# A change to a kernel

A Trainium2 kernel in raw Bass. Each change is traced through the code before it is run; then its result is given, and at the end why.

## The kernel

This version passes the check below. Parts that the changes do not touch are left out, as marked.

~~~python
from contextlib import ExitStack
import numpy as np
import concourse.bass as bass
from concourse import mybir
F32 = mybir.dt.float32
BF16 = mybir.dt.bfloat16
U32 = mybir.dt.uint32
ACT = mybir.ActivationFunctionType
ALU = mybir.AluOpType
AX_X = mybir.AxisListType.X
P = 128
SEQS = 4
T = 1024
CH = 512
CHUNKS = T // CH
ALL = SEQS * T
# ... lines 17 to 19 left out
def done(t):
    return t + 1 + PRIME
def freed(t):
    return t - 1 + PRIME
# ... lines 24 to 35 left out
def semaphores(ctx, nc, stage, names):
    made = [nc.alloc_semaphore(f"{stage}_{n}") for n in names.split()]
    ctx.callback(nc.clear_and_free_semaphores, made)
    return made
def load_constants(nc, mem, dram):
    with ExitStack() as ctx:
        (loaded,) = semaphores(ctx, nc, "init", "loaded")
        block = ctx.enter_context(nc.Block())
        @block.sync
        def _(sp):
            n = 0
            for name in ("centre", "mean", "ident"):
                sp.dma_start(mem[name][:], dram[name]).then_inc(loaded, 16)
                n += 16
            sp.wait_ge(loaded, n)
def layer_norm(nc, mem, name, source, into, shifted=False, rms_into=None, loads=(), arriving=None):
# ... lines 52 to 57 left out
    with ExitStack() as ctx:
        def sb(what, shape):
            return ctx.enter_context(nc.sbuf_tensor(f"{name}_{what}", shape, F32))
# ... lines 61 to 65 left out
        bank = [ctx.enter_context(nc.psum_tensor(f"{name}_bank{n}", [P, CH], F32)) for n in range(8)]
        loaded, moved, centred, squared, variance, logged, rooted, through = semaphores(
# ... lines 68 to 70 left out
        if loads:
            @block.sync
            def _(sp):
# ... lines 74 to 78 left out
                for to, of in loads:
                    sp.dma_start(to, of).then_inc(loaded, 16)
                sp.wait_ge(loaded, 16 * len(loads))
                if arriving is not None:
                    for n in arrived:
                        sp.wait_ge(n, 16 * (ALL // CH // AHEAD))
# ... lines 85 to 152 left out
def min_gru(nc, mem, dram):
    x = mem["x"]
    LAYERS = ((0, 0), (1, 2))
    with ExitStack() as ctx:
        def sb(name, shape, dt=F32):
            return ctx.enter_context(nc.sbuf_tensor(f"gru_{name}", shape, dt))
# ... lines 159 to 163 left out
        cand, update, keep, gate, value, scan, mix = (
            sb(name, [P, 2, 2, CH]) for name in "cand update keep gate value scan mix".split())
        bank = [[ctx.enter_context(nc.psum_tensor(f"gru_bank{layer}{g}", [P, CH], F32)) for g in range(3)]
                for layer in range(2)]
# ... lines 168 to 176 left out
        def _(pe):
            prime(pe, "gates")
            def step(b, k, live):
                for layer, lag in LAYERS:
                    if live(lag):
# ... lines 182 to 184 left out
                        pe.wait_ge(s["fed"][layer], freed(t + 1))
                        pe.wait_ge(s["keep"][layer], freed(t + 1))
# ... lines 187 to 192 left out
        def _(act):
            prime(act, "cand update gate keep")
            def step(b, k, live):
                for layer, lag in LAYERS:
                    if live(lag):
                        t = b * 2 + k - lag
                        act.wait_ge(s["gates"][layer], done(t))
                        act.wait_ge(s["h"][layer], freed(t))
# ... lines 201 to 206 left out
        def _(pool):
            prime(pool, "off")
            pool.sem_inc(x_done, PRIME)
            def step(b, k, live):
                if live(3):
                    t = b * 2 + k - 3
                    pool.wait_ge(s["h"][1], done(t))
                    nc.gpsimd.tensor_tensor(x[:, cols(t)], x[:, cols(t)], mix[:, 1, 1 - k], ALU.add
                                            ).then_inc(x_done, 1)
                for layer, lag in LAYERS:
                    if live(lag):
                        t = b * 2 + k - lag
                        pool.wait_ge(s["scan"][layer], done(t))
                        if layer == 0:
                            pool.wait_ge(s["h"][0], freed(t))
                        else:
                            pool.wait_ge(x_done, freed(t))
# ... lines 224 to 227 left out
        def _(dve):
            prime(dve, "low fed value scan gated h")
            def step(b, k, live):
                scanned = [(layer, b * 2 + k - lag) for layer, lag in LAYERS if live(lag)]
                def feed(layer, t):
# ... lines 233 to 236 left out
                    nc.vector.scalar_tensor_tensor(value[:, layer, k], bank[layer][0][:], 0.0, cand[:, layer, k],
                                                   ALU.max, ALU.add).then_inc(s["fed"][layer], 1)
# ... lines 239 to 241 left out
                for layer, t in mixed:
                    dve.wait_ge(s["off"][layer], done(t))
                    dve.wait_ge(s["keep"][layer], done(t))
                    nc.vector.tensor_tensor(mix[:, layer, 1 - k], mix[:, layer, 1 - k], keep[:, layer, 1 - k],
                                            ALU.mult).then_inc(s["gated"][layer], 1)
                for layer, t in mixed:
                    dve.wait_ge(s["gated"][layer], done(t))
                    to = h[1][:, cols(t)] if layer == 0 else mix[:, 1, 1 - k]
                    nc.vector.tensor_tensor(to, mix[:, layer, 1 - k], h[layer][:, cols(t)], ALU.add
# ... lines 251 to 253 left out
                for layer, t in scanned:
                    dve.wait_ge(s["fed"][layer], done(t))
                    dve.wait_ge(s["update"][layer], done(t))
                    nc.vector.tensor_tensor(value[:, layer, k], value[:, layer, k], update[:, layer, k], ALU.mult
                                            ).then_inc(s["value"][layer], 1)
                for layer, t in scanned:
                    dve.wait_ge(s["value"][layer], done(t))
                    dve.wait_ge(s["gate"][layer], done(t))
                    dve.wait_ge(s["off"][layer], freed(t))
                    start = 0.0 if k == 0 else scan[:, layer, 0, CH - 1:CH]
                    if k == 1:
                        dve.wait_ge(s["scan"][layer], freed(t + 1))
                    nc.vector.tensor_tensor_scan(scan[:, layer, k], gate[:, layer, k], value[:, layer, k], start,
                                                 ALU.mult, ALU.add).then_inc(s["scan"][layer], 1)
            steps(dve, step, CHUNKS, 3)
MOE = ("experts_ready cleared_tile cleared logits biased best "
       "same preferred first chosen turned rows "
       "ranked totals totals_copied running ahead further blocks ends base based slot own_slot slots expert_no clipped "
       "block_expert scattered spare owned emptied loaded0 loaded1 columns_turned columns picked up act down out stored0 stored1 "
       "back added")
E = 8
PARTS = 4
TOKEN_TILES = ALL // P
GROUP = 4
PAIRS = -(-(TOKEN_TILES + E - 1) // (2 * GROUP))
BLOCKS = PAIRS * 2 * GROUP
ROW = P + 1
def experts(nc, mem, dram):
    x, mean, ident = mem["x"], mem["mean"], mem["ident"]
    with ExitStack() as ctx:
        def sb(name, shape, dt=F32):
            return ctx.enter_context(nc.sbuf_tensor(f"moe_{name}", shape, dt))
        normed = sb("normed", [P, ALL])
        router = sb("router", [P, E])
        router_b = sb("router_b", [P, E])
        order = sb("order", [P, E])
        before = sb("before", [P, P])
        index = sb("index", [P, BLOCKS])
        going = sb("going", [P, E * TOKEN_TILES])
# ... lines 293 to 299 stand in the diff
        layer_norm(nc, mem, "moe_norm", x, normed, loads=[
            (router[:], dram["router_w"]), (router_b[:], dram["router_b"].partition_broadcast(P)),
            (order[:], dram["order"].partition_broadcast(P)), (before[:], dram["before"]),
            (numbers[:], dram["numbers"]),
# ... lines 304 to 310 stand in the diff
        rows = sb("rows", [P, TOKEN_TILES, ROW])
        total = sb("total", [P, E, TOKEN_TILES])
        running = sb("running", [P, E, TOKEN_TILES])
        ahead = sb("ahead", [P, E, TOKEN_TILES])
        further = sb("further", [P, E, TOKEN_TILES])
        blocks = sb("blocks", [P, E])
        ends = sb("ends", [P, E])
        base = sb("base", [P, E])
        own_slot = sb("own_slot", [P, TOKEN_TILES])
        slots = sb("slots", [P, TOKEN_TILES], U32)
        passed = sb("passed", [1, BLOCKS, E])
        expert_no = sb("expert_no", [1, BLOCKS])
        block_expert = sb("block_expert", [1, BLOCKS], U32)
        slot_rows = sb("slot_rows", [P, 2, GROUP, ROW])
        columns = sb("columns", [P, 2, GROUP * P])
# ... lines 326 to 332 stand in the diff
        from_experts = nc.dram_tensor("moe_from_experts", (ALL + BLOCKS * P, P), F32, kind="Internal").ap()
        bank = [ctx.enter_context(nc.psum_tensor(f"moe_bank{n}", [P, CH], F32)) for n in range(8)]
        s = dict(zip(MOE.split(), semaphores(ctx, nc, "moe", MOE)))
        loaded, stored = (s["loaded0"], s["loaded1"]), (s["stored0"], s["stored1"])
        (expert_weights,) = semaphores(ctx, nc, "moe", "expert_weights")
        returned = semaphores(ctx, nc, "moe", " ".join(f"returned{n}" for n in range(2 * SEQS)))
        block = ctx.enter_context(nc.Block())
        def group_of(scratch, n):
            return scratch[n * GROUP * P:(n + 1) * GROUP * P].rearrange("(j p) d -> p j d", p=P)
        @block.sync
        def _(sp):
# ... lines 344 to 350 stand in the diff
                            dram["moe_w2"][e].rearrange("(c p) n -> p c n", p=P))]
            for to, of in loads:
                sp.dma_start(to, of).then_inc(expert_weights, 16)
            sp.wait_ge(expert_weights, 16 * len(loads))
            sp.sem_inc(s["experts_ready"], 1)
            sp.wait_ge(s["scattered"], 16 * TOKEN_TILES)
            for n in range(2 * PAIRS):
                if n >= 2:
                    sp.wait_ge(s["columns_turned"], n - 1 + PRIME)
                    sp.wait_ge(s["owned"], n - 1)
                sp.dma_start(slot_rows[:, n % 2], group_of(to_experts, n)).then_inc(loaded[n % 2], 16)
            for n in range(2):
                sp.wait_ge(stored[n], 16 * GROUP * PAIRS)
            for t in range(2 * SEQS):
                sp.dma_start(rows[:, 4 * t:4 * t + 4, 0:P],
                             from_experts[t * CH:(t + 1) * CH].rearrange("(j p) d -> p j d", p=P)
# ... lines 367 to 370 left out
        def _(pe):
            for name in "logits turned columns_turned up down".split():
                pe.sem_inc(s[name], PRIME)
            for t in range(2 * SEQS):
                k = t % 2
                if t >= 2:
                    pe.wait_ge(s["biased"], freed(t))
# ... lines 378 to 381 left out
                if t >= 2:
                    pe.wait_ge(s["rows"], freed(t))
# ... lines 384 to 387 left out
            pe.wait_ge(s["chosen"], done(2 * SEQS - 1))
            everyone = chosen[:].rearrange("p t e -> p (t e)")
# ... lines 390 to 394 left out
            with pe.Fori(0, PAIRS) as b:
                for g in range(2):
                    n = b * 2 + g
                    pe.wait_ge(loaded[g], b * 16 + 16)
                    pe.wait_ge(s["columns"], freed(n))
                    for j in range(GROUP):
                        last = nc.tensor.transpose(bank[g][:, j * P:(j + 1) * P], slot_rows[:, g, j, 0:P], ident[:])
                    last.then_inc(s["columns_turned"], 1)
                for m in range(2 * GROUP + 1):
                    if m < 2 * GROUP:
                        i = b * 2 * GROUP + m
                        g, j = divmod(m, GROUP)
                        if j == 0:
                            pe.wait_ge(s["columns"], done(b * 2 + g))
                        pe.wait_ge(s["picked"], done(i))
                        pe.wait_ge(s["act"], freed(i))
                        for c in range(PARTS):
                            last = nc.tensor.matmul(bank[2 + m % 2][:, c * P:(c + 1) * P],
                                                    w1_now[:, m % 4, c * P:(c + 1) * P],
                                                    columns[:, g, j * P:(j + 1) * P], start=True, stop=True)
                        last.then_inc(s["up"], 1)
                    if m >= 1:
                        i = b * 2 * GROUP + m - 1
                        g, j = divmod(m - 1, GROUP)
                        if j == 0:
                            pe.wait_ge(s["out"], freed(b * 2 + g))
# ... lines 421 to 430 stand in the diff
                    pe.wait_ge(s["added"], t - 1)
                for j in range(4):
                    last = nc.tensor.transpose(bank[6 + t % 2][:, j * P:(j + 1) * P], rows[:, 4 * t + j, 0:P],
                                               ident[:])
# ... lines 435 to 449 stand in the diff
                for m in range(2 * GROUP):
                    i = b * 2 * GROUP + m
                    act.wait_ge(s["up"], done(i))
                    act.wait_ge(s["down"], freed(i))
                    for c in range(PARTS):
# ... lines 455 to 463 stand in the diff
            pool.wait_ge(s["slots"], 1)
            pool.wait_ge(s["cleared"], 16 * 2 * PAIRS)
            pool.wait_ge(s["rows"], done(2 * SEQS - 1))
            for n in range(TOKEN_TILES):
                nc.gpsimd.indirect_dma_start(to_experts, bass.IndirectOffsetOnAxis(slots[:, n:n + 1], 0),
                                             rows[:, n], None).then_inc(s["scattered"], 16)
            pool.wait_ge(s["scattered"], 16 * TOKEN_TILES)
            for n in range(BLOCKS):
                g, j = divmod(n, GROUP)
                if j == 0:
                    pool.wait_ge(s["owned"], g + 1)
                    pool.wait_ge(s["out"], g + 1 + PRIME)
                nc.gpsimd.indirect_dma_start(from_experts, bass.IndirectOffsetOnAxis(owners[:, n:n + 1], 0),
                                             out_rows[:, g % 2, j], None).then_inc(stored[g % 2], 16)
                if j == GROUP - 1 and g >= 1:
                    pool.wait_ge(stored[(g - 1) % 2], 16 * GROUP * ((g - 1) // 2 + 1))
                    pool.sem_inc(s["emptied"], 1)
            for n in range(2):
# ... lines 482 to 490 stand in the diff
            nc.vector.tensor_copy(rows[:, :, P], numbers[:, 0:TOKEN_TILES])
            nc.vector.tensor_scalar(slots_before[:], index[:], float(P), None, ALU.mult)
            with dve.Fori(0, SEQS) as b:
                for k in range(2):
                    t = b * 2 + k
                    dve.wait_ge(s["logits"], done(t))
                    dve.wait_ge(s["chosen"], freed(t))
                    nc.vector.tensor_tensor(logits[:, k], bank[4 + k][:, 0:4 * E].rearrange("p (j e) -> p j e", e=E),
                                            router_b[:].unsqueeze(1).broadcast_to([P, 4, E]), ALU.add
                                            ).then_inc(s["biased"], 1)
                for k in range(2):
                    t = b * 2 + k
                    dve.wait_ge(s["biased"], done(t))
                    nc.vector.tensor_reduce(best[:, k], logits[:, k], AX_X, ALU.max).then_inc(s["best"], 1)
                for k in range(2):
                    t = b * 2 + k
                    dve.wait_ge(s["best"], done(t))
                    nc.vector.tensor_tensor(logits[:, k], logits[:, k], best[:, k].unsqueeze(2).broadcast_to([P, 4, E]),
                                            ALU.is_equal).then_inc(s["same"], 1)
                for k in range(2):
                    t = b * 2 + k
                    dve.wait_ge(s["same"], done(t))
                    nc.vector.tensor_tensor(logits[:, k], logits[:, k],
                                            order[:].unsqueeze(1).broadcast_to([P, 4, E]), ALU.mult
                                            ).then_inc(s["preferred"], 1)
                for k in range(2):
                    t = b * 2 + k
                    dve.wait_ge(s["preferred"], done(t))
                    nc.vector.tensor_reduce(best[:, k], logits[:, k], AX_X, ALU.max).then_inc(s["first"], 1)
                for k in range(2):
                    t = b * 2 + k
                    dve.wait_ge(s["first"], done(t))
                    nc.vector.tensor_tensor(chosen[:, bass.ds(t * 4, 4)], logits[:, k],
                                            best[:, k].unsqueeze(2).broadcast_to([P, 4, E]), ALU.is_equal
                                            ).then_inc(s["chosen"], 1)
                for k in range(2):
                    t = b * 2 + k
                    dve.wait_ge(s["turned"], done(t))
                    nc.vector.tensor_scalar(rows[:, bass.ds(t * 4, 4), 0:P],
                                            bank[6 + k][:].rearrange("p (j d) -> p j d", j=4), 1.0, None, ALU.mult
                                            ).then_inc(s["rows"], 1)
# ... lines 532 to 538 left out
            nc.vector.tensor_tensor_scan(flat(running), going[:], flat(total), 0.0, ALU.mult, ALU.add
# ... lines 540 to 546 left out
            nc.vector.tensor_reduce(blocks[:], further[:], AX_X, ALU.add).then_inc(s["blocks"], 1)
            dve.wait_ge(s["blocks"], 1)
            nc.vector.tensor_tensor_scan(ends[:], going[:, 1:1 + E], blocks[:], 0.0, ALU.mult, ALU.add
# ... lines 550 to 554 left out
            nc.vector.tensor_tensor(ahead[:], ahead[:], base[:].unsqueeze(2).broadcast_to([P, E, TOKEN_TILES]),
                                    ALU.add).then_inc(s["based"], 1)
            dve.wait_ge(s["based"], 1)
            dve.wait_ge(s["ranked"], 1)
            nc.vector.scalar_tensor_tensor(ahead[:], ahead[:], float(P), by_expert(bank[0][:, 0:TOKEN_TILES * E]),
                                           ALU.mult, ALU.add).then_inc(s["slot"], 1)
            dve.wait_ge(s["slot"], 1)
            nc.vector.tensor_tensor(ahead[:], ahead[:], chosen[:].rearrange("p t e -> p e t"), ALU.mult
                                    ).then_inc(s["slot"], 1)
            dve.wait_ge(s["slot"], 2)
            nc.vector.tensor_reduce(own_slot[:], ahead[:].rearrange("p e t -> p t e"), AX_X, ALU.add
                                    ).then_inc(s["own_slot"], 1)
            dve.wait_ge(s["own_slot"], 1)
            nc.vector.tensor_copy(slots[:], own_slot[:]).then_inc(s["slots"], 1)
            nc.vector.tensor_tensor(passed[:], index[0:1].unsqueeze(2).broadcast_to([1, BLOCKS, E]),
                                    ends[0:1].unsqueeze(1).broadcast_to([1, BLOCKS, E]), ALU.is_ge
                                    ).then_inc(s["expert_no"], 1)
            dve.wait_ge(s["expert_no"], 1)
            nc.vector.tensor_reduce(expert_no[:], passed[:], AX_X, ALU.add).then_inc(s["expert_no"], 1)
            dve.wait_ge(s["expert_no"], 2)
            nc.vector.tensor_scalar(expert_no[:], expert_no[:], float(E - 1), None, ALU.min
                                    ).then_inc(s["clipped"], 1)
            dve.wait_ge(s["clipped"], 1)
# ... lines 578 to 603 stand in the diff
                                        ALU.add).then_inc(s["added"], 1)
SSM = ("folded zeroed decay decay_ready uz raw tap z conv0 conv1 "
       "conv u dbc dt_low hi rest1 mid rest2 parts dtraw size small over dtlog dt")
SCAN = ("dtu b c b_all c_all da0 da1 dbu state0 state1 carried seen seen_apart y gated out branch "
        "weights fc3 fc1_folded squared power logged rstd normed joined up hidden0 half hidden1 down x "
        "centred spread_squared variance spread_logged rooted ready operands")
STATES = 16
CHUNK_STEPS = STATES
ALL_STEPS = 2 * SEQS * STATES
POST = STATES + 4
LAST_STEP = POST + (2 * SEQS - 1) * STATES + 15
APART = (3, 7, 11, 15)
def up_to(n, each=1):
    return (n + 1) * each
def apart_through(i):
    return i // STATES * len(APART) + sum(n <= i % STATES for n in APART)
# ... lines 620 to 623 left out
def home(ctx, nc):
    return {name: ctx.enter_context(nc.sbuf_tensor(f"home_{name}", [P, 2, ALL], F32)) for name in ("dt", "u", "z")}
def mamba(nc, mem, dram):
# ... lines 627 to 630 left out
    with ExitStack() as ctx:
        def sb(name, shape, dt=F32):
            return ctx.enter_context(nc.sbuf_tensor(f"ssm_{name}", shape, dt))
# ... lines 634 to 639 left out
        pick = sb("pick", [P, 2 * STATES, P], BF16)
# ... lines 641 to 648 left out
        layer_norm(nc, mem, "ssm_norm", mem["x"], branch, rms_into=x0, loads=[(in_w, dram["in_w"])] + [(to[:], dram[name]) for to, name in (
            (dbc_w, "dbc_w"), (out_w, "out_w"), (pick, "pick"), (rms_w, "rms1"),
            (conv_w, "conv_w"), (conv_b, "conv_b"), (dt_b, "dt_b"), (skip, "skip"), (a_log, "a_log"))]
            + [(dt_w[32:40], dram["dt_w"])])
# ... lines 653 to 657 left out
        parts = sb("parts", [P, ALL], BF16)
# ... lines 659 to 671 left out
        bank = [ctx.enter_context(nc.psum_tensor(f"ssm_bank{n}", [P, CH], F32)) for n in range(8)]
        s = dict(zip(SSM.split(), semaphores(ctx, nc, "ssm", SSM)))
        r = dict(zip(SCAN.split(), semaphores(ctx, nc, "scan", SCAN)))
        block = ctx.enter_context(nc.Block())
        def posted(i, at):
            t, phase = divmod(i - POST - at, STATES)
# ... lines 678 to 681 left out
        def _(sp):
            for to, name in ((fc1, "fc1"), (fc2, "fc2"), (rms2, "rms2"), (mlp_b, "mlp_b")):
                sp.dma_start(to[:], dram[name]).then_inc(r["weights"], 16)
            sp.wait_ge(s["dbc"], done(2 * SEQS - 1))
            sp.dma_start(fc3[:], dram["fc3"]).then_inc(r["fc3"], 16)
# ... lines 687 to 689 left out
            loads = attend_loads(mem, dram, 0) + attend_loads(mem, dram, 1)
            for to, of in loads:
                sp.dma_start(to, of).then_inc(r["operands"], 16)
            sp.wait_ge(r["operands"], 16 * len(loads))
        @block.tensor
        def _(pe):
# ... lines 696 to 698 left out
            with pe.Fori(0, SEQS) as b:
                for k in range(2):
                    t = b * 2 + k
                    pe.wait_ge(s["z"], freed(t))
# ... lines 703 to 708 left out
            with pe.Fori(0, SEQS) as b:
                for k in range(2):
                    t = b * 2 + k
                    pe.wait_ge(s["rest1"], freed(t))
# ... lines 713 to 716 left out
                for k in range(2):
                    t = b * 2 + k
                    pe.wait_ge(s["dt_low"], done(t))
                    pe.wait_ge(s["over"], freed(t))
# ... lines 721 to 726 left out
            for i in range(LAST_STEP + 1):
# ... lines 728 to 774 left out
                if t is not None:
# ... lines 776 to 779 left out
                    for m, to in enumerate((W0, W1)):
                        nc.tensor.matmul(bank[to][:], fc1[:, m], chunk_of(dt[:, 0], t), start=True, stop=True
                                         ).then_inc(r["up"], 1)
# ... lines 783 to 791 left out
                if t is not None:
# ... lines 793 to 798 left out
                    last.then_inc(r["down"], 1)
# ... lines 800 to 810 left out
        def _(act):
# ... lines 812 to 817 left out
            def step(b, k, live):
                t = b * 2 + k
                if live(0):
                    act.wait_ge(s["uz"], done(t))
                    act.wait_ge(s["conv"], freed(t))
                    act.wait_ge(s["raw"], freed(t + 1))
# ... lines 824 to 828 left out
                    act.wait_ge(s["u"], freed(t))
# ... lines 830 to 844 left out
            with act.Fori(0, SEQS) as b:
                for k in range(2):
                    t = b * 2 + k
                    act.wait_ge(s["dbc"], done(t))
                    act.wait_ge(s["dtraw"], freed(t))
                    nc.scalar.activation(dt_low[:, k], bank[k][32:64, :], ACT.Copy).then_inc(s["dt_low"], 1)
                    nc.scalar.activation(parts[:, cols(t)], bank[k][:], ACT.Copy).then_inc(s["hi"], 1)
                for k in range(2):
                    t = b * 2 + k
                    act.wait_ge(s["dtraw"], done(t))
                    act.wait_ge(s["dt"], freed(t))
# ... lines 856 to 871 left out
            for i in range(LAST_STEP + 1):
# ... lines 873 to 879 left out
                if real(i):
# ... lines 881 to 883 left out
                    nc.scalar.activation(b_all[:, i % 2], bank[B0][:], ACT.Copy).then_inc(r["b_all"], 1)
                if real(i - 3) and (i - 3) % STATES in APART:
# ... lines 886 to 888 left out
                    nc.scalar.activation(c_all[:], bank[C0][:], ACT.Copy).then_inc(r["c_all"], 1)
# ... lines 890 to 904 left out
                if t is not None:
                    for m, of in enumerate((W0, W1)):
                        act.wait_ge(r["up"], 2 * t + m + 1)
# ... lines 908 to 925 left out
        def _(pool):
# ... lines 927 to 937 left out
            def increments(t):
                if t >= 2:
                    pool.wait_ge(r["dbu"], up_to((t - 1) * STATES - 1))
                nc.gpsimd.tensor_tensor(dtu[:, t % 2], dt[:, :, t * CH:(t + 1) * CH], u[:, :, t * CH:(t + 1) * CH],
                                        ALU.mult).then_inc(r["dtu"], 1)
# ... lines 943 to 971 left out
        def _(dve):
# ... lines 973 to 977 left out
            nc.vector.tensor_scalar(in_w, in_w, rms_w[:, 0:1], None, ALU.mult).then_inc(s["folded"], 1)
            dve.wait_ge(r["weights"], 64)
            nc.vector.tensor_scalar(fc1[:], fc1[:], rms2[:, 0:1], None, ALU.mult).then_inc(r["fc1_folded"], 1)
            dve.wait_ge(s["decay"], 1)
            nc.vector.tensor_scalar(decay[:], decay[:], -1.0, None, ALU.mult).then_inc(s["decay_ready"], 1)
# ... lines 983 to 995 left out
            with dve.Fori(0, SEQS) as b:
                for k in range(2):
# ... lines 998 to 1002 left out
                    nc.vector.tensor_scalar(parts[64:128, cols(t)], rest[64:128, k], 1.0, None, ALU.mult).then_inc(s["mid"], 1)
# ... lines 1004 to 1007 left out
                    nc.vector.tensor_scalar(parts[96:128, cols(t)], rest[96:128, k], 1.0, None, ALU.mult).then_inc(s["parts"], 1)
# ... lines 1009 to 1015 left out
            for i in range(LAST_STEP + 1):
# ... lines 1017 to 1034 left out
                if t is not None:
                    dve.wait_ge(r["down"], up_to(t))
                    dve.wait_ge(r["joined"], up_to(t))
                    nc.vector.scalar_tensor_tensor(chunk_of(x, t), bank[W0][:], mlp_b[:, 4:5], chunk_of(x, t),
                                                   ALU.add, ALU.add).then_inc(r["x"], 1)
# ... lines 1040 to 1061 left out
                if real(j) and j % STATES not in APART:
# ... lines 1063 to 1066 left out
                    nc.vector.tensor_tensor(seen[:, j % 2], state[:, j % RING],
                                            bank[C0][:].unsqueeze(1).broadcast_to([P, 2, CH]),
                                            ALU.mult).then_inc(r["seen"], 1)
HEADS = 8
HEAD = 64
WINDOW = 64
INNER = HEADS * HEAD
TILE = 128
TILES = T // TILE
HID = 341
HID_PARTS = [(0, 128), (128, 128), (256, 85)]
# ... lines 1078 to 1082 left out
LAYER_CHUNKS = ALL // CH
# ... lines 1084 to 1088 left out
TURNED = 3
def attend_operands(ctx, nc, mem):
    def sb(name, shape, dt=F32):
        return ctx.enter_context(nc.sbuf_tensor(f"ffn_{name}", shape, dt))
# ... lines 1093 to 1114 left out
        "b1": sb("b1", [P, LAYERS, 2, PARTS_OF_HID]),
        "b2": sb("b2", [P, LAYERS]),
    }
def attend_loads(mem, dram, layer):
    loads = [(mem["wqkv"][layer], dram["wqkv"][layer]),
# ... lines 1120 to 1126 left out
    for c, (first, size) in enumerate(HID_PARTS):
# ... lines 1128 to 1131 left out
        for to, of in ((0, 32), (32, 0)):
# ... lines 1133 to 1138 left out
def ffn(nc, mem, dram):
    x, branch, ident, centre, mean = (mem[name] for name in ("x", "branch", "ident", "centre", "mean"))
    with ExitStack() as ctx:
        def sb(name, shape, dt=F32):
            return ctx.enter_context(nc.sbuf_tensor(f"at_{name}", shape, dt))
        wqkv, wo, turn, scales, w1, w2, ln_g, ln_b, b1, b2 = (mem[name] for name in (
            "wqkv", "wo", "turn", "scales", "w1", "w2", "ln_g", "ln_b", "b1", "b2"))
        qk, square, prob, qT, pT, oT, hidden, normed = (mem[name] for name in (
# ... lines 1147 to 1171 left out
        s = dict(zip(FFN.split(), semaphores(ctx, nc, "ffn", FFN)))
# ... lines 1173 to 1186 left out
        def _(sp):
# ... lines 1188 to 1193 left out
            for to, name in ((eye16, "eye16"), (mask, "mask")):
                sp.dma_start(to[:], dram[name]).then_inc(s["masks"], 16)
# ... lines 1196 to 1232 left out
        def _(pe):
# ... lines 1234 to 1260 left out
            def up(c, m, p, to):
                first, size = HID_PARTS[p]
# ... lines 1263 to 1265 left out
            def gates(c):
# ... lines 1267 to 1270 left out
                for p in range(PARTS_OF_HID):
                    if p == 2 and c >= 1:
                        pe.wait_ge(s["branch"], up_to(c - 1))
                    up(c, 1, p, GATE_BANK[p]).then_inc(s["gates"], 1)
            def values(c, parts):
                for p in parts:
# ... lines 1277 to 1280 left out
                    up(c, 0, p, VALUE_BANK[p]).then_inc(s["values"], 1)
            def down(c, parts):
# ... lines 1283 to 1287 left out
                if parts[-1] == PARTS_OF_HID - 1:
                    last.then_inc(s["down"], 1)
            for g in range(LAST + 1):
# ... lines 1291 to 1387 left out
                if real(n):
# ... lines 1389 to 1395 left out
                    for pair in range(4):
                        for q, values_of in ((0, v_mix), (1, v)):
                            for odd in range(2):
                                h = 2 * pair + odd
                                to = slice(HEAD * odd, HEAD * odd + HEAD)
# ... lines 1401 to 1413 left out
        def _(act):
# ... lines 1415 to 1422 left out
            def gelus(c):
                if c >= 1:
                    act.wait_ge(s["down"], up_to(c - 1))
                for p, (first, size) in enumerate(HID_PARTS):
                    act.wait_ge(s["gates"], c * PARTS_OF_HID + p + 1)
                    nc.scalar.activation(hidden[0:size, p], glu[GATE_BANK[p]][0:size, :], ACT.Gelu,
                                         bias=b1[0:size, c // LAYER_CHUNKS, 1, p:p + 1]).then_inc(s["gelu"], 1)
# ... lines 1430 to 1434 left out
            for g in range(LAST + 1):
# ... lines 1436 to 1464 left out
                if real(n):
# ... lines 1466 to 1471 left out
                    nc.scalar.activation(rnorm[:, n % 2], log[:, n % 2], ACT.Exp, scale=-0.5,
                                         bias=float(15 * np.log(2.0))).then_inc(s["rnorm"], 1)
# ... lines 1474 to 1476 left out
                if real(g):
# ... lines 1478 to 1487 left out
                    nc.scalar.activation(v[:, g % HELD], one[:], ACT.Copy).then_inc(s["v_copied"], 1)
# ... lines 1489 to 1499 left out
                if real(n):
# ... lines 1501 to 1503 left out
                    nc.scalar.activation(pT[:].rearrange("p h j -> p (h j)"), two[:].rearrange("p a n -> p (a n)"),
                                         ACT.Copy).then_inc(s["pT_copied"], 1)
# ... lines 1506 to 1508 left out
        def _(pool):
            for g in range(LAST + 1):
# ... lines 1511 to 1522 left out
                if real(n):
                    pool.wait_ge(s["added"], up_to(n))
                    pool.wait_ge(s["rnorm"], up_to(n))
                    nc.gpsimd.tensor_tensor(heads, heads,
                                            rnorm[:, n % 2].unsqueeze(2).broadcast_to([P, 2 * HEADS, HEAD]),
                                            ALU.mult).then_inc(s["scaled"], 1)
# ... lines 1529 to 1534 left out
        def _(dve):
            nc.vector.memset(hs[64:128, :, 0:1], 0.0).then_inc(s["edge"], 1)
            nc.vector.memset(hs2[64:128, :, 0:1], 0.0).then_inc(s["edge"], 1)
            def tables(layer):
                for n in range(2):
                    nc.vector.tensor_tensor(turn[layer][:, n], turn[layer][:, n],
                                            scales[:, layer, n].unsqueeze(1).broadcast_to([P, TILES, 2, HEAD]),
                                            ALU.mult).then_inc(s["tables"], 1)
# ... lines 1543 to 1553 left out
            def prods(c, parts):
                for p in parts:
# ... lines 1556 to 1558 left out
                    nc.vector.scalar_tensor_tensor(hidden[0:size, p], glu[VALUE_BANK[p]][0:size, :],
                                                   b1[0:size, c // LAYER_CHUNKS, 0, p:p + 1], hidden[0:size, p],
                                                   ALU.add, ALU.mult).then_inc(s["prod"], 1)
            def leave(c):
                dve.wait_ge(s["down"], up_to(c))
                to = chunk_of(branch, c) if c < LAYER_CHUNKS else chunk_of(x, c)
# ... lines 1565 to 1568 left out
                nc.vector.scalar_tensor_tensor(to, glu[DOWN_BANK][:], b2[:, c // LAYER_CHUNKS:c // LAYER_CHUNKS + 1], to,
                                               ALU.add, ALU.add).then_inc(s["branch"], 1)
            tables(0)
            for g in range(LAST + 1):
                n = g - NORM
                if real(n):
                    dve.wait_ge(s["square"], up_to(n))
                    nc.vector.tensor_reduce(sums[:, n % 2], square[:, n % 2].rearrange("p (h d) -> p h d", d=HEAD),
                                            AX_X, ALU.add).then_inc(s["sums"], 1)
# ... lines 1578 to 1587 left out
                    for m in range(2):
                        of = qk[:, n % 2, m * INNER:(m + 1) * INNER].rearrange("p (h d) -> p h d", d=HEAD)
                        to = direct[:, n % TURNED, m * INNER:(m + 1) * INNER].rearrange("p (h d) -> p h d", d=HEAD)
                        nc.vector.tensor_tensor(
                            to, of, table[:, 0, n % TILES, m:m + 1].broadcast_to([P, HEADS, HEAD]), ALU.mult)
                    for half in range(2):
                        h0, h1 = 32 * half, 32 * (1 - half)
                        for m in range(2):
                            of = qk[:, n % 2, m * INNER:(m + 1) * INNER].rearrange("p (h d) -> p h d", d=HEAD)
                            to = crossed[:, n % 2, m * INNER:(m + 1) * INNER].rearrange("p (h d) -> p h d", d=HEAD)
# ... lines 1598 to 1602 left out
                if real(n):
                    dve.wait_ge(s["prob"], up_to(n))
                    nc.vector.tensor_reduce(total[:, n % 2], prob[:, n % 2], AX_X, ALU.add).then_inc(s["total"], 1)
# ... lines 1606 to 1613 left out
                if c is not None:
# ... lines 1615 to 1617 left out
                    nc.vector.tensor_tensor(at, at, glu[WO_BANK][:], ALU.add).then_inc(s["attended"], 1)
# ... lines 1619 to 1640 left out
def program(nc, dram, out, stages=None):
    dram = {**dram, "out": out}
    with ExitStack() as ctx:
        mem = {name: ctx.enter_context(nc.sbuf_tensor(name, shape, F32)) for name, shape in (
# ... lines 1645 to 1653 left out
def shape_constants():
    eye = np.eye(P, dtype=np.float32)
    mean = np.full((P, P), 1.0 / P, np.float32)
    pick = np.zeros((P, 32, P), np.float32)
    for first in (0, 64, 96):
        pick[first + np.arange(32), np.arange(32)] = 1.0
    query, key = np.arange(TILE)[:, None] % WINDOW, np.arange(TILE)[None, :] % WINDOW
    own = (np.arange(TILE)[:, None] < WINDOW) == (np.arange(TILE)[None, :] < WINDOW)
    masked = np.where(own, key > query, query > key)
    first = masked | ((np.arange(TILE)[:, None] < WINDOW) & (np.arange(TILE)[None, :] >= WINDOW))
    mask = np.where(np.stack([masked, first], 1), np.float32(-1e30), np.float32(0))
    half = np.arange(0, HEAD, 2, dtype=np.float32)
# ... lines 1666 to 1682 left out
def laid_out(i):
# ... lines 1684 to 1688 left out
    for first in (0, 64, 96):
        dbc[:, first:first + 32] = x_proj[:, 8:40]
    fc2 = i["L1_attn_fc2_w"].T
    b1 = np.zeros((2, 2, 3 * P), i["L1_ffn_b1"].dtype)
# ... lines 1693 to 1730 left out
def kernel(**inputs):
# ... lines 1732 to 1737 left out
    dram = {k[3:]: nc.dram_tensor(k, v.shape, mybir.dt.from_np(v.dtype), kind="ExternalInput").ap()
# ... lines 1739 to 1741 left out
    result = run_bass_kernel_spmd(nc, [arrays], core_ids=[0]).results[0]["out_x"]
    return np.ascontiguousarray(np.asarray(result).T).reshape(SEQS, T, P)
~~~

## The check

Each version is built for the chip and then run in the instruction-level simulator with its race detector on. The run must end, and the outputs must be finite and agree with the reference within bounds. A version can fail by a data race, a semaphore race, a deadlock, NaN or inf, wrong values, a read of memory that it has not written, or a refusal by the build. The simulator fills memory that was never written with NaN and refuses most reads of bytes that still belong to an earlier tile. The race detector takes semaphore waits and drains, with what follows from them, as order. Queue order serves between TensorE's matmuls and transposes, except in the row-tile case below; on another engine it does not order a compute instruction's write after an earlier compute instruction's read, whatever the distance. It also counts as data races, when nothing orders them, two engines on one PSUM bank and 32-partition quadrant, reads included; two matmuls from different row tiles of one tiling mode into one bank and quadrant; and two Pool instructions in which different Q7 cores both read or both write the same 16 partitions, the cores being counted from each operand's start partition. A wait on an engine's compute instruction covers its earlier compute instructions. Most reads of SBUF or PSUM bytes last written under another tensor's name are refused, padding included.

## Change 1, to the kernel above

~~~diff
--- before.py
+++ after.py
@@ -293,7 +293,7 @@
         w1 = sb("w1", [P, E, PARTS * P])
         w2 = sb("w2", [P, E, PARTS * P])
         b1 = sb("b1", [P, E, PARTS])
-        b2 = sb("b2", [1, E, P])
+        b2 = sb("b2", [P, E, P])
         numbers = sb("numbers", [P, TOKEN_TILES + 1])
         slots_before = sb("slots_before", [P, BLOCKS])
         spare = sb("spare", [P, 2, GROUP])
@@ -304,7 +304,6 @@
             (index[:], dram["index"].partition_broadcast(P)), (going[:], dram["going"].partition_broadcast(P))])
         owners = sb("owners", [P, BLOCKS], U32)
         empty = sb("empty", [P, GROUP, ROW])
-        ones = sb("ones", [1, P])
         logits = sb("logits", [P, 2, 4, E])
         best = sb("best", [P, 2, 4])
         chosen = sb("chosen", [P, TOKEN_TILES, E])
@@ -326,7 +325,7 @@
         w1_now = sb("w1_now", [P, 4, PARTS * P])
         w2_now = sb("w2_now", [P, 4, PARTS * P])
         b1_now = sb("b1_now", [P, 4, PARTS])
-        b2_now = sb("b2_now", [1, 4, P])
+        b2_now = sb("b2_now", [P, 2 * GROUP, P])
         hidden = sb("hidden", [P, 2, PARTS, P])
         out_rows = sb("out_rows", [P, 2, GROUP, P])
         to_experts = nc.dram_tensor("moe_to_experts", (BLOCKS * P, ROW), F32, kind="Internal").ap()
@@ -344,7 +343,7 @@
             sp.wait_ge(s["cleared_tile"], 1)
             for n in range(2 * PAIRS):
                 sp.dma_start(group_of(to_experts, n), empty[:]).then_inc(s["cleared"], 16)
-            loads = [(b1[:], dram["moe_b1"]), (b2[:], dram["moe_b2"])]
+            loads = [(b1[:], dram["moe_b1"]), (b2[:], dram["moe_b2"].partition_broadcast(P))]
             for e in range(E):
                 loads += [(w1[:, e], dram["moe_w1"][e]),
                            (w2[:, e].rearrange("p (c n) -> p c n", n=P),
@@ -421,10 +420,10 @@
                         pe.wait_ge(s["act"], done(i))
                         to = bank[4 + g][:, j * P:(j + 1) * P]
                         for c in range(PARTS):
-                            nc.tensor.matmul(to, hidden[:, (m - 1) % 2, c], w2_now[:, (m - 1) % 4, c * P:(c + 1) * P],
-                                             start=c == 0, stop=False)
-                        nc.tensor.matmul(to, ones[:], b2_now[:, (m - 1) % 4], start=False, stop=True
-                                         ).then_inc(s["down"], 1)
+                            last = nc.tensor.matmul(to, hidden[:, (m - 1) % 2, c],
+                                                    w2_now[:, (m - 1) % 4, c * P:(c + 1) * P],
+                                                    start=c == 0, stop=c == PARTS - 1)
+                        last.then_inc(s["down"], 1)
             for t in range(2 * SEQS):
                 pe.wait_ge(returned[t], 16)
                 if t >= 2:
@@ -435,15 +434,10 @@
                 last.then_inc(s["back"], 1)
         @block.scalar
         def _(act):
-            for name in "columns act out".split():
+            for name in "columns act".split():
                 act.sem_inc(s[name], PRIME)
             act.preload_act_table_set("gelu_and_others")
             with act.Fori(0, PAIRS) as b:
-                def result(g):
-                    act.wait_ge(s["down"], done(b * 2 * GROUP + g * GROUP + GROUP - 1))
-                    act.wait_ge(s["emptied"], freed(b * 2 + g))
-                    nc.scalar.activation(out_rows[:, g], bank[4 + g][:].rearrange("p (j d) -> p j d", j=GROUP),
-                                         ACT.Copy).then_inc(s["out"], 1)
                 for g in range(2):
                     act.wait_ge(s["columns_turned"], done(b * 2 + g))
                     nc.scalar.activation(columns[:, g], bank[g][:], ACT.Copy).then_inc(s["columns"], 1)
@@ -455,9 +449,6 @@
                         last = nc.scalar.activation(hidden[:, m % 2, c], bank[2 + m % 2][:, c * P:(c + 1) * P],
                                                     ACT.Gelu, bias=b1_now[:, m % 4, c:c + 1])
                     last.then_inc(s["act"], 1)
-                    if m == GROUP + 1:
-                        result(0)
-                result(1)
         @block.gpsimd
         def _(pool):
             pool.sem_inc(s["emptied"], PRIME)
@@ -482,9 +473,8 @@
                 pool.wait_ge(stored[n], 16 * GROUP * PAIRS)
         @block.vector
         def _(dve):
-            for name in "biased best same preferred first chosen rows picked".split():
+            for name in "biased best same preferred first chosen rows picked out".split():
                 dve.sem_inc(s[name], PRIME)
-            nc.vector.memset(ones[:], 1.0)
             nc.vector.memset(empty[:, :, 0:P], 0.0)
             nc.vector.tensor_copy(empty[:, :, P], numbers[:, TOKEN_TILES:].broadcast_to([P, GROUP])
                                   ).then_inc(s["cleared_tile"], 1)
@@ -578,26 +568,43 @@
             nc.vector.tensor_copy(block_expert[:], expert_no[:]).then_inc(s["block_expert"], 1)
             dve.wait_ge(s["block_expert"], 1)
             dve.wait_ge(s["experts_ready"], 1)
-            with dve.Fori(0, PAIRS) as b:
+            def pick(b, m):
+                i = b * 2 * GROUP + m
+                half = m % 4
+                if m % GROUP == 0:
+                    g = m // GROUP
+                    dve.wait_ge(loaded[g], b * 16 + 16)
+                    own = bass.ds(b * 2 * GROUP + m, GROUP)
+                    nc.vector.scalar_tensor_tensor(spare[:, g], slot_rows[:, g, :, P], float(ALL),
+                                                   slots_before[:, own], ALU.is_ge, ALU.mult
+                                                   ).then_inc(s["spare"], 1)
+                    dve.wait_ge(s["spare"], b * 2 + g + 1)
+                    nc.vector.tensor_tensor(owners[:, own], slot_rows[:, g, :, P], spare[:, g], ALU.add
+                                            ).then_inc(s["owned"], 1)
+                dve.wait_ge(s["up"], freed(i))
+                e = dve.value_load(block_expert[0:1, bass.ds(i, 1)], min_val=0, max_val=E - 1)
+                nc.vector.tensor_copy(w1_now[:, half], w1[:, bass.ds(e, 1)])
+                nc.vector.tensor_copy(b1_now[:, half], b1[:, bass.ds(e, 1)])
+                nc.vector.tensor_copy(b2_now[:, m], b2[:, bass.ds(e, 1)])
+                nc.vector.tensor_copy(w2_now[:, half], w2[:, bass.ds(e, 1)]).then_inc(s["picked"], 1)
+            def result(b, g):
+                dve.wait_ge(s["emptied"], freed(b * 2 + g))
+                dve.wait_ge(s["down"], done(b * 2 * GROUP + g * GROUP + GROUP - 1))
+                nc.vector.tensor_tensor(out_rows[:, g], bank[4 + g][:].rearrange("p (j d) -> p j d", j=GROUP),
+                                        b2_now[:, g * GROUP:(g + 1) * GROUP], ALU.add).then_inc(s["out"], 1)
+            BEHIND = 2
+            for m in range(2 * GROUP):
+                pick(0, m)
+                if m == GROUP + BEHIND - 1:
+                    result(0, 0)
+            with dve.Fori(1, PAIRS) as b:
                 for m in range(2 * GROUP):
-                    i = b * 2 * GROUP + m
-                    half = m % 4
-                    if m % GROUP == 0:
-                        g = m // GROUP
-                        dve.wait_ge(loaded[g], b * 16 + 16)
-                        own = bass.ds(b * 2 * GROUP + m, GROUP)
-                        nc.vector.scalar_tensor_tensor(spare[:, g], slot_rows[:, g, :, P], float(ALL),
-                                                       slots_before[:, own], ALU.is_ge, ALU.mult
-                                                       ).then_inc(s["spare"], 1)
-                        dve.wait_ge(s["spare"], b * 2 + g + 1)
-                        nc.vector.tensor_tensor(owners[:, own], slot_rows[:, g, :, P], spare[:, g], ALU.add
-                                                ).then_inc(s["owned"], 1)
-                    dve.wait_ge(s["up"], freed(i))
-                    e = dve.value_load(block_expert[0:1, bass.ds(i, 1)], min_val=0, max_val=E - 1)
-                    nc.vector.tensor_copy(w1_now[:, half], w1[:, bass.ds(e, 1)])
-                    nc.vector.tensor_copy(b1_now[:, half], b1[:, bass.ds(e, 1)])
-                    nc.vector.tensor_copy(b2_now[:, half], b2[:, bass.ds(e, 1)])
-                    nc.vector.tensor_copy(w2_now[:, half], w2[:, bass.ds(e, 1)]).then_inc(s["picked"], 1)
+                    pick(b, m)
+                    if m == GROUP + BEHIND - 1:
+                        result(b, 0)
+                    if m == BEHIND - 1:
+                        result(b - 1, 1)
+            result(PAIRS - 1, 1)
             for t in range(2 * SEQS):
                 dve.wait_ge(s["back"], t + 1)
                 nc.vector.tensor_tensor(x[:, t * CH:(t + 1) * CH], x[:, t * CH:(t + 1) * CH], bank[6 + t % 2][:],
~~~

### Trace

1. Hunks in order.
 - `b2` goes from `[1, E, P]` to `[P, E, P]`.
 - `ones` is dropped.
 - `b2_now` goes from `[1, 4, P]` to `[P, 2 * GROUP, P]`.
 - The `b2` load uses `partition_broadcast(P)`.
 - PE's bias matmul is gone. `stop` falls at `c == PARTS - 1`, and `down` is incremented by the last of four matmuls into `bank[4 + g]`.
 - ACT loses the priming of `out` and `result`, with its waits on `down` and `emptied`.
 - DVE primes `out` and loses the `ones` memset.
 - The DVE pick loop becomes `pick` and `result`. Pair 0 is peeled, `Fori(1, PAIRS)` follows, and a final `result(PAIRS - 1, 1)` closes.

2. Sizes. TOKEN_TILES = 32, so PAIRS = ceil(39/8) = 5, BLOCKS = 40, and there are 10 groups. A tile of one partition already reserved its bytes on all partitions, so `b2` stays at 4096 B. `b2_now` goes from 2048 to 4096 B, and `ones` returns 512 B. Net growth is 1536 B per partition. Part of the total is left out and the growth is small.

3. Load of `b2`. Does the source have the destination's shape? The destination is [P, 8, 128]. The shape of `dram["moe_b2"]` is set in left-out lines. If it is (8, 128), the broadcast gives exactly [P, 8, 128]. If it is (1, 8, 128), a unit dimension may remain. The printed `tensor_copy(w1_now[:, half], w1[:, bass.ds(e, 1)])` shows [P, 512] against [P, 1, 512] taken by a copy, but that says nothing certain about a DMA. This stays a small open risk. The source repeats under a zero step, which the Trainium skill's DMA page allows for a source. Completion: `sp.wait_ge(expert_weights, 16 * len(loads))`, then `experts_ready`, for which DVE waits before any pick. All partitions of `b2` are written before the first read.

4. Arithmetic. Before, `to` = hidden.T @ w2 plus ones.T @ b2, one bias row for each token row. Now `out_rows[p, j, :] = bank[p, j, :] + b2_now[p, 4g + j, :]`. `pick(b, m)` puts the expert of block b*8+m in slot m, and m = 4g + j. The slots match. `start=c == 0` still opens each block's columns. The four blocks of a bank run one after another, so a later `start` clears bits only of finished groups and leaves their data, as the Trainium skill's PSUM page states.

5. Operand legality. `result` reads one PSUM tensor and one SBUF tensor and writes fp32 to SBUF; all are [P, 4, 128]. VectorE may take one tensor input from PSUM. This is legal.

6. Is `b2_now` written before `result` reads it, on the same engine, where queue order is no fence? `result(0, 0)` stands after pick(0, 5) and waits for `down` at done(3). PE's down(3) follows up(3), which waited `picked` at done(3). That increment sits on the `w2_now` copy, issued after the `b2_now` copy, so it covers slots 0..3. `result(b, 1)` waits for down(b*8+7), which follows picked(b*8+7), covering slots 4..7. Closed by `dve.wait_ge(s["down"], done(...))`.

7. Is a slot of `b2_now` overwritten while `result` still reads it? Slots 0..3 are read by result(b, 0) after pick(b, 5) and rewritten from pick(b+1, 0). That pick first waits `up` at freed(i), meaning up(b, 6) is done. up(b, 6) waited picked(b, 6), which DVE issued after result(b, 0). The wait on `spare` covers it as well.
 Slots 4..7 are read by result(b, 1), after pick(b+1, 1). pick(b+1, 4) waits for up(b+1, 2), which needed picked(b+1, 2), issued after that result. Meanwhile pick(b+1, 0) and pick(b+1, 1) write only slots 0 and 1, away from 4..7. With the old four slots the late read would have met the overwrite; with eight it does not.

8. The other `_now` buffers. `w2_now[:, m % 4]` is rewritten at i after up(i-2). PE's order is up(i-3), down(i-4), up(i-2), so down(i-4) is complete. `b1_now`: up(i-2) waited `act` at done(i-4). Both hold across the pair boundary, since down(7) precedes the next pair's up(0).

9. `spare` and `owners`. `spare[:, 0]` of pair b+1 is written after the read by the `owned` instruction of (b, 0). The wait for the `spare` instruction of (b, 1) came after that read and covers it. `spare[:, 1]` is covered by the next pair's `spare` instruction of g = 0. In the peel the counts are 1 and 2; in the loop at b = 1 they are 3 and 4. They continue correctly. SP still waits `owned` at n-1.

10. `bank[4 + g]`. DVE reads after all four downs of the group. PE's next write there waits `out` at freed(n), which is the result of n-2. For n = 2, result(0, 0) is done; for n = 3, PE waits for result(0, 1). ACT no longer touches these banks, and banks 4 and 5 are separate. No collision.

11. `out_rows` and `emptied`. result(n) waits n-1+PRIME: groups up to n-2 are stored. Pool at g = n-1 waits for `out` of n-1, scatters, waits `stored` of n-2, then increments. n = 1: Pool at g = 0 makes no increment, and freed(1) = PRIME is met by the priming. n = 9: the wait is 8+PRIME, given after Pool's g = 8, which needs result(4, 0), issued earlier. There is no cycle here.

12. Can DVE's in-order stream block PE? result(b, 0) sits after pick(b, 5) and needs down(b, 3), which PE issues after up(b, 4); that needs picked(b, 4), already given. result(b-1, 1) sits after pick(b, 1) and needs down(b-1, 7), which is PE's m = 8 of pair b-1 and needs picked(b-1, 7) and `act`, both independent of pair b. down(b, 0) waits `out` of 2b-2, given in the previous pair. down(b, 4) waits `out` of 2b-1, given after pick(b, 1). In the peel, pick(0, 0) and pick(0, 1) pass on the priming of `up`, and pick(0, 5) waits up(3), which needs picked(3). The loads for pair b need columns_turned and owned of pair b-1, both before. After the loop, result(4, 1) waits down(39), whose picks are all done. Trips of `result`: g = 0 for b = 0..4, g = 1 for b = 0..3 in the loop and 4 at the end; ten in group order. No deadlock.

13. Semaphore `out`. The priming and all increments now come from DVE, and results are ordered among themselves, since result(n) follows down waits that depend on picks issued after result(n-1) or on Pool's wait for its `out`. ACT primes only `columns act`, so `out` is not primed twice. `ones` has no remaining reader. ACT's removed waits protected only `out_rows` and the banks, which `result` on DVE now guards; `hidden` keeps `act.wait_ge(s["down"], freed(i))`.

14. Builder matters. `pick(0, m)` passes plain integers to `bass.ds` and to `value_load`; `b - 1` in the loop starts at 0. Eight more `value_load` calls stand outside the loop; register limits cannot be formed from the printed lines.

15. Weighing. No fault was met. The riskiest new access is the late read of `b2_now[:, 4:8]` by `result(b - 1, 1)`, closed by the eight slots and, for the rewrite, by `dve.wait_ge(s["up"], freed(i))`. What remains is the shape of the broadcast source and register use, which would be a build refusal. The forecast is that the version passes.

Verdict before the run: it passes the check (chance of passing: 85 in 100).

### Result

The version passed the check. It also gave the right result on a Trainium2 chip.

## Why change 1 passed

A near version failed with a data race:

~~~text
PsumBankConflict: PSUM bank conflict (core 0): DVE READ(moe_bank4) and the earlier PE WRITE(moe_bank4) both use PSUM bank 4, partitions 0-31, and nothing orders them: the earlier instruction is PE instruction #174 and engine DVE is only synchronized with PE instructions through #166.
Prior Instruction I-1430 :  PE Matmult out=[dt.float32@moe_bank4_set+128:[[512, 128], [1, 128]]] in=[dt.float32@moe_w2_now_set+896:[[2048, 128], [1, 128]], dt.float32@moe_hidden_set+896:[[1024, 128], [1, 128]]] start_tensor_calc=False stop_tensor_calc=True tile_size=(128, 128) tile_position=(0, 0)  update:S[moe_down]++1
[cut]
~~~

From that version to this one:

~~~diff
--- before.py
+++ after.py
@@ -326,5 +326,5 @@
         w2_now = sb("w2_now", [P, 4, PARTS * P])
         b1_now = sb("b1_now", [P, 4, PARTS])
-        b2_now = sb("b2_now", [P, 4, P])
+        b2_now = sb("b2_now", [P, 2 * GROUP, P])
         hidden = sb("hidden", [P, 2, PARTS, P])
         out_rows = sb("out_rows", [P, 2, GROUP, P])
@@ -586,30 +586,24 @@
                 nc.vector.tensor_copy(w1_now[:, half], w1[:, bass.ds(e, 1)])
                 nc.vector.tensor_copy(b1_now[:, half], b1[:, bass.ds(e, 1)])
-                nc.vector.tensor_copy(b2_now[:, half], b2[:, bass.ds(e, 1)])
+                nc.vector.tensor_copy(b2_now[:, m], b2[:, bass.ds(e, 1)])
                 nc.vector.tensor_copy(w2_now[:, half], w2[:, bass.ds(e, 1)]).then_inc(s["picked"], 1)
-            def result(b, m):
-                i = b * 2 * GROUP + m
-                g, j = divmod(m, GROUP)
-                if j == 0:
-                    dve.wait_ge(s["emptied"], freed(b * 2 + g))
-                dve.wait_ge(s["down"], done(i))
-                last = nc.vector.tensor_tensor(out_rows[:, g, j], bank[4 + g][:, j * P:(j + 1) * P], b2_now[:, m % 4],
-                                               ALU.add)
-                if j == GROUP - 1:
-                    last.then_inc(s["out"], 1)
+            def result(b, g):
+                dve.wait_ge(s["emptied"], freed(b * 2 + g))
+                dve.wait_ge(s["down"], done(b * 2 * GROUP + g * GROUP + GROUP - 1))
+                nc.vector.tensor_tensor(out_rows[:, g], bank[4 + g][:].rearrange("p (j d) -> p j d", j=GROUP),
+                                        b2_now[:, g * GROUP:(g + 1) * GROUP], ALU.add).then_inc(s["out"], 1)
             BEHIND = 2
             for m in range(2 * GROUP):
                 pick(0, m)
-                if m >= BEHIND:
-                    result(0, m - BEHIND)
+                if m == GROUP + BEHIND - 1:
+                    result(0, 0)
             with dve.Fori(1, PAIRS) as b:
                 for m in range(2 * GROUP):
                     pick(b, m)
-                    if m >= BEHIND:
-                        result(b, m - BEHIND)
-                    else:
-                        result(b - 1, m - BEHIND + 2 * GROUP)
-            for m in range(2 * GROUP - BEHIND, 2 * GROUP):
-                result(PAIRS - 1, m)
+                    if m == GROUP + BEHIND - 1:
+                        result(b, 0)
+                    if m == BEHIND - 1:
+                        result(b - 1, 1)
+            result(PAIRS - 1, 1)
             for t in range(2 * SEQS):
                 dve.wait_ge(s["back"], t + 1)
~~~

The easiest place to break is PSUM bank 4 or 5. PE fills one bank with the four blocks of a group, column part by column part, while DVE now reads that bank.

The near version waited `dve.wait_ge(s["down"], done(i))` for one block and read only `bank[4 + g][:, j * P:(j + 1) * P]`. Nothing held PE back from the next block's columns in the same bank. The message shows this: DVE, synchronized with PE only through #166, reads `moe_bank4`, while PE #174 writes at `+128`. The offsets +896 in `moe_hidden` and `moe_w2_now` make that block 1, c = 3. The DVE read is therefore likely that of block 0.

Disjoint columns do not help. The rule goes by bank and quadrant, as the check, the message and the Trainium skill's PSUM page all say.

This version waits for `done(b * 2 * GROUP + g * GROUP + GROUP - 1)`, the group's last block, before one read of the whole bank. On the other side, `pe.wait_ge(s["out"], freed(b * 2 + g))` keeps PE off the bank until the result of two groups earlier is done. Reading later makes the biases live longer; `b2_now` with `2 * GROUP` slots keeps `pick(b, 0)` and `pick(b, 1)` off slots 4 to 7, which `result(b - 1, 1)` still needs.

The trace in hindsight. The forecast was right. Step 10 decided it: "DVE reads after all four downs of the group", together with PE's wait on `out`. It gave that point only a few words and did not say that reading after each block would conflict with PE in the same bank. Step 7 rightly tied the late read to the eight slots. Step 3 rested on the left-out shape of `moe_b2`, step 2 on an incomplete space total, and step 14 on unseen register limits. The pass settles that the build accepts all three and that the bias values agree with the reference.

To carry over. When evacuation of a PSUM bank moves to another engine, check that its wait covers the last matmul into that bank before PE's next wait, not only the columns read, and that operands needed by the later read keep their slots until then.
